# A change to a kernel

A Trainium2 kernel in raw Bass. Each change is traced through the code before it is run; then its result is given, and at the end why.

## The inputs

From the reference program:

~~~python
kernel_name = 'mk_gnn_preln_d2_gnn_r8_7b52c6'
~~~

The reference program's inputs, by name, type and shape:

~~~text
x: float32 [6250, 128]
src: int32 [100000]
dst: int32 [100000]
edge_attr_128: float32 [100000, 128]
L0_gnn_W1_nbr: float32 [128, 128]
L0_gnn_W1_root: float32 [128, 128]
L0_gnn_b1: float32 [128]
L0_gnn_W2_nbr: float32 [128, 128]
L0_gnn_W2_root: float32 [128, 128]
L0_gnn_b2: float32 [128]
L1_gnn_W: float32 [256, 384]
L1_gnn_b: float32 [256]
L1_gnn_gamma: float32 [256]
L1_gnn_beta: float32 [256]
~~~

## The kernel

This version passes the check below. Parts that the changes do not touch are left out, as marked.

~~~python
import concourse.bass as bass
from concourse import mybir
from contextlib import ExitStack
def build_gnn(nc, x, src_cols, dst_cols, src_rows, dst_rows, edge_t, w1n, w1r, w2n, w2r, b1, b2,
              wab, wc, lb, gamma_beta, out, edges):
    F32, BF16, I32, I16 = mybir.dt.float32, mybir.dt.bfloat16, mybir.dt.int32, mybir.dt.int16
    ALU = mybir.AluOpType
    ACT = mybir.ActivationFunctionType
    AX = mybir.AxisListType
    ds = bass.ds
    P = 128
    NP, F = x.shape
    NT = NP // P
    NB = 7
    NI = NT // NB
    GT = 4
    GE = GT * P
    NG = edge_t.shape[0]
    TILES = NG * GT
    E = edges
    SL = 4
    ITER = NG // SL
    H2 = 2 * F
# ... lines 24 to 33 stand in the diff
        def sb(name, shape, dt=F32):
            return ctx.enter_context(nc.sbuf_tensor(name, shape, dt))
        def dram(name, shape, dt=F32):
            return nc.dram_tensor(name, shape, dt).ap()
        def sem(name):
            return ctx.enter_context(nc.semaphore(name))
        h_tab = [dram("h0_tab", (NP, F)), dram("h1_tab", (NP, F))]
        p_tab = dram("p_tab", (NP, H2))
        z_tab = dram("z_tab", (NG, P, 2 * GE))
# ... lines 43 to 46 left out
        X = sb("X", [P, NT, F])
        H = sb("H", [P, NT, F])
        Q = sb("Q", [P, 3, NT, H2], BF16)
# ... lines 50 to 55 left out
        WAB = sb("WAB", [P, 2 * H2])
        WC = sb("WC", [P, H2])
        B1, B2 = sb("B1", [P, F]), sb("B2", [P, F])
        LB = sb("LB", [P, 2])
        GB = sb("GB", [P, 4])
        iota_i = sb("iota_i", [P, F], I32)
        iota = sb("iota", [P, F])
        upper = sb("upper", [P, F])
# ... lines 64 to 66 left out
        wneg = sb("wneg", [P, NT])
        wpos = sb("wpos", [P, NT])
        words = sb("words", [1, NG], I32)
        words2 = sb("words2", [1, NG], I32)
        inv_deg = sb("inv_deg", [P, NT])
        ones = sb("ones", [P, P])
        ones_bf = sb("ones_bf", [P, P], BF16)
        bn = sb("bn", [P, 24])
        ARENA = 11776
        arena = sb("arena", [P, ARENA])
        q_space = Q[:].rearrange("p a b c -> p (a b c)").bitcast(F32)
        def carve(space, at, *shape, dt=F32):
            n = 1
            for d in shape:
                n *= d
            w = n if dt in (F32, I32) else n // 2
            assert at + w <= space.shape[1], (at, w)
            v = space[:, at:at + w]
            if dt != F32:
                v = v.bitcast(dt)
            if len(shape) == 2:
                v = v.rearrange("p (a b) -> p a b", a=shape[0])
            elif len(shape) == 3:
                v = v.rearrange("p (a b c) -> p a b c", a=shape[0], b=shape[1])
            return v, at + w
        AGG, _ = carve(arena, 0, NT, F + 1)
# ... lines 93 to 107 left out
        group_at, a = carve(q_space, a, NG)
        rows, a = carve(q_space, a, SL * GT, F)
        onehot, a = carve(q_space, a, 2, GE)
        hs, a = carve(q_space, a, F)
        hst, a = carve(q_space, a, F)
        winhot, a = carve(q_space, a, WT, NT, dt=BF16)
        ranked, a = carve(q_space, a, WT * NT)
        rank, a = carve(q_space, a, WT)
        hist, a = carve(q_space, a, TILES)
# ... lines 117 to 135 stand in the diff
            return PS[:, ds(bank, 1), cols].rearrange("p a f -> p (a f)")
        def banks(n):
            return PS[:, n:n + 2, :].rearrange("p a b -> p (a b)")[:, 0:NB * F]
        def bc(ap, n):
            return ap.unsqueeze(2).to_broadcast([ap.shape[0], ap.shape[1], n])
        def rep(ap, n):
# ... lines 142 to 147 stand in the diff
            k.source, k.h_ready, k.stored = sem(f"{name}_source"), sem(f"{name}_h_ready"), sem(f"{name}_stored")
        def norm_sems(k, name):
            k.centred, k.squared = sem(f"{name}_centred"), sem(f"{name}_squared")
            k.squares_used = sem(f"{name}_squares_used")
            k.var, k.root = sem(f"{name}_var"), sem(f"{name}_root")
        in_idx, in_x, in_w = sem("in_idx"), ring("in_x", NI), sem("in_w")
# ... lines 154 to 166 left out
        for c in range(2):
            k = Sems()
            k.onehot_ready, k.sum_ready = sem(f"conv{c}_onehot_ready"), sem(f"conv{c}_sum_ready")
            k.sum_added = sem(f"conv{c}_sum_added")
# ... lines 171 to 184 left out
        pq.turned, pq.evicted, pq.product = sem("pq_turned"), sem("pq_evicted"), sem("pq_product")
        pq.p_ready, pq.p_stored = sem("pq_p_ready"), ring("pq_p_stored", 2)
        pq.part, pq.rest = ring("pq_part", 3), ring("pq_rest", 2)
        srt = Sems()
        srt.win_ready, srt.winhot_ready = sem("sort_win_ready"), sem("sort_winhot_ready")
        srt.hist_ready, srt.hist_taken = sem("sort_hist_ready"), sem("sort_hist_taken")
        srt.total_ready, srt.hist_turned = sem("sort_total_ready"), sem("sort_hist_turned")
        srt.hist_t_ready, srt.base_summed, srt.base_ready = (
            sem("sort_hist_t_ready"), sem("sort_base_summed"), sem("sort_base_ready"))
        srt.base_stored, srt.base_in = sem("sort_base_stored"), sem("sort_base_in")
        srt.passed_ready, srt.words_summed = sem("sort_passed_ready"), sem("sort_words_summed")
        srt.words_ready = sem("sort_words_ready")
        srt.ranked, srt.pos_ready = sem("sort_ranked"), sem("sort_pos_ready")
        p1 = Sems()
        p1.oht_ready, p1.oht_used, p1.z_ready = sem("pass1_oht_ready"), sem("pass1_oht_used"), sem("pass1_z_ready")
        p1.done, p1.stats_done = sem("pass1_done"), sem("pass1_stats_done")
        p1.edges_landed, p1.z_stored = ring("pass1_edges_landed", SL), ring("pass1_z_stored", SL)
        norm = Sems()
# ... lines 203 to 215 stand in the diff
        def stepper(eng, s, base=0):
            n = [0]
            def step(ins):
                n[0] += 1
                ins.then_inc(s, 1)
                eng.wait_ge(s, base + n[0])
            step.n = n
            return step
        def windows(eng, g, words=words):
            word = nc.values_load(words[0:1, ds(g, 1)], engines=(eng.engine,), min_val=0,
                                  max_val=64 * (NT - 1) + NT - 1,
                                  skip_runtime_bounds_check_because="src and dst lie in the padded nodes")
            return eng.snap(word // 64), eng.snap(word % 64 + 1)
        def window(w):
            return nc.s_assert_within(w, 0, NT - 1,
                                      skip_runtime_bounds_check_because="src and dst lie in the padded nodes")
        def tick(eng, reg):
            eng.reg_add(reg, reg, 1)
            return eng.snap(reg, min_val=1, max_val=NG * NT)
        def in_turn(eng, lag, body):
            lead = max(1, -(-lag // SL))
            for i in range(lead):
                for s in range(SL):
                    body(i, s)
            with eng.Fori(lead, ITER) as i:
                for s in range(SL):
# ... lines 242 to 247 stand in the diff
            if isinstance(i, int) and not 0 <= i < ITER:
                return None
            return i, s
        def rows_of(tab, i):
            return tab[ds(i * (NB * P), NB * P), :].rearrange("(j p) f -> p j f", p=P)
        def sorted_rows(g):
            return m_tab[ds(g * GE, GE), :].rearrange("(t p) f -> p t f", p=P)
        def columns(tab, g):
            return tab[:, ds(g * GT, GT)]
# ... lines 257 to 280 left out
        def _(sp):
# ... lines 282 to 316 left out
            def load_edges(g, s):
                sp.dma_start(ebuf[:, s, :], square(edge_t, g)).then_inc(p1.edges_landed[s], 16)
                sp.dma_start(d16[:, s, :], row16(dst16_tab, g)).then_inc(p1.edges_landed[s], 16)
# ... lines 320 to 323 left out
            def edges_in_z_out(i, s):
                g = i * SL + s
                if not (isinstance(i, int) and i == ITER - 1):
                    sp.wait_ge(p1.done, g + SL + 1)
                    load_edges(g + SL, s)
                sp.wait_ge(p1.z_ready, g + SL + 1)
                sp.dma_start(square(z_tab, g), zb[:, s, :]).then_inc(p1.z_stored[s], 16)
            with sp.Fori(0, ITER - 1) as i:
                for s in range(SL):
                    edges_in_z_out(i, s)
            for s in range(SL):
                edges_in_z_out(ITER - 1, s)
# ... lines 336 to 355 stand in the diff
                             ).then_inc(fin.out[i % 3], 16)
            all_stored(sp, fin.out)
        @block.gpsimd
        def _(pool):
            nc.gpsimd.iota(iota_i[:], pattern=[[1, F]], base=0, channel_multiplier=0).then_inc(iota_done, 1)
            nc.gpsimd.iota(win_i[:, 0, :], pattern=[[-P, NT]], base=0, channel_multiplier=0).then_inc(iota_done, 1)
            nc.gpsimd.iota(win_i[:, 1, :], pattern=[[P, NT]], base=0, channel_multiplier=1).then_inc(iota_done, 1)
            nc.gpsimd.iota(group_at_i, pattern=[[GE, NG]], base=0, channel_multiplier=0).then_inc(iota_done, 1)
            nc.gpsimd.memset(ones[:], 1.0)
            nc.gpsimd.memset(ones_bf[:], 1.0)
            nc.gpsimd.memset(AGG, 0.0).then_inc(agg_zeroed, 1)
            def gather_all(n, table, buf, width, freed, before):
                for g in range(NG):
                    s = g % SL
                    if g >= SL:
                        pool.wait_ge(freed, before + g - SL + 1)
                        pool.sem_inc(wait_done, 1)
# ... lines 373 to 379 left out
            gather_all(0, h_tab[0], rows, F, conv[0].group_done, 0)
            pool.wait_ge(node[0].h_ready, NI)
            nc.gpsimd.memset(AGG, 0.0).then_inc(agg_zeroed, 1)
            pool.wait_ge(node[0].stored, 16 * NI)
            gather_all(1, h_tab[1], rows, F, conv[1].group_done, 0)
            all_stored(pool, pq.p_stored)
# ... lines 386 to 404 stand in the diff
                for i in range(NI):
                    act.wait_ge(k.centred, i + 1)
                    if i >= 2:
                        act.wait_ge(k.squares_used, i - 1)
# ... lines 409 to 412 left out
            for c in range(2):
# ... lines 414 to 419 left out
                if c == 0:
                    act.sem_inc(srt.hist_taken, 1)
                with act.Fori(0, ITER) as i:
                    act.wait_ge(n.root_turned, i + 1)
                    act.sem_inc(wait_done, 1)
# ... lines 425 to 427 left out
                    nc.scalar.copy(hst, PS[:, 2, 0:F]).then_inc(n.root_lhs, 1)
# ... lines 429 to 463 left out
            def evict(i, s):
                g = i * SL + s
                act.wait_ge(p1.done, g + SL + 1)
                if not (isinstance(i, int) and i == 0):
                    act.wait_ge(p1.z_stored[s], i * 16)
                    act.wait_ge(p1.stats_done, g - SL + 1)
                for h in range(2):
                    ins = nc.scalar.activation(zb[:, s, h * GE:(h + 1) * GE], PS[:, 2 * s + h, :], ACT.Identity,
                                               bias=LB[:, h:h + 1])
                ins.then_inc(p1.z_ready, 1)
            all_stored(act, pq.p_stored)
            act.wait_ge(pq.part[2], CH)
            act.sem_inc(p1.z_ready, SL)
# ... lines 477 to 511 stand in the diff
            step = stepper(dve, chain)
            dve.wait_ge(iota_done, 4)
            step(v.tensor_copy(iota[:], iota_i[:]))
            step(v.tensor_copy(wneg[:], win_i[:, 0, :]))
            step(v.tensor_copy(wpos[:], win_i[:, 1, :]))
            step(v.tensor_scalar(ident[:], iota[:], wpos[:, 0:1], None, ALU.is_equal))
            step(v.tensor_copy(group_at, group_at_i))
            step(v.tensor_scalar(upper[:], iota[:], wpos[:, 0:1], None, ALU.is_gt))
            v.tensor_copy(upper_bf[:], upper[:]).then_inc(consts, 1)
# ... lines 521 to 528 left out
            def layer_norm(k, out_ready):
                step(v.tensor_scalar(stat[:, 1, :], stat[:, 0, :], -1.0 / F, None, ALU.mult))
                for i in range(NI + 1):
                    if i < NI:
                        t = slice(i * NB, (i + 1) * NB)
                        v.tensor_tensor(H[:, t, :], X[:, t, :], bc(stat[:, 1, t], F), ALU.add).then_inc(k.centred, 1)
# ... lines 535 to 560 left out
            def add_sums(k, n, w):
                dve.wait_ge(k.sum_ready, n)
                dve.wait_ge(k.sum_added, n)
                cols = slice(0, F + 1) if k is conv[0] else slice(0, F)
                a = AGG[:, ds(w, 1), cols].rearrange("p a b -> p (a b)")
                v.tensor_tensor(a, a, pair_sums((n + 1) % 2, cols), ALU.add).then_inc(k.sum_added, 1)
            def sum_by_window(k, g, pair, before):
                lo, hi = windows(dve, g)
                with dve.Fori(lo, hi) as w:
                    n, w = tick(dve, pair), window(w)
                    v.scalar_tensor_tensor(onehot[:, ds(n % 2, 1), :].rearrange("p a (t b) -> p (a t) b", b=P),
                                           bc(dst_f[:, ds(g * GT, GT)], P), wneg[:, ds(w, 1)],
                                           rep(iota[:], GT), ALU.add, ALU.is_equal).then_inc(k.onehot_ready, 1)
# ... lines 574 to 578 left out
            def place_by_rank(i):
                dve.wait_ge(srt.ranked, i + 1)
                at = dve.snap(i * 3)
                v.tensor_tensor(ranked.rearrange("p (h b) -> p h b", h=2), PS[:, 4:6, 0:WT * NT // 2],
                                winhot.rearrange("p (h a) b -> p h (a b)", h=2), ALU.mult).then_inc(srt_step, 1)
                dve.wait_ge(srt_step, at + 1)
                v.tensor_reduce(rank, ranked.rearrange("p (a b) -> p a b", b=NT), AX.X, ALU.add).then_inc(srt_step, 1)
                dve.wait_ge(srt_step, at + 2)
                v.tensor_copy(pos_i[:, ds(i * WT, WT)], rank).then_inc(srt_step, 1)
                dve.wait_ge(srt_step, at + 3)
# ... lines 589 to 608 stand in the diff
            dve.wait_ge(words_in, 16)
            dve.wait_ge(floats_ready, 1)
            step(v.tensor_scalar(pos_i[:], src_i[:], 7, None, ALU.logical_shift_right))
            v.tensor_copy(src_win, pos_i[:]).then_inc(srt.win_ready, 1)
            dve.wait_ge(srt.win_ready, 1)
            for c in range(2):
                k, n = conv[c], node[c]
                dve.wait_ge(agg_zeroed, c + 1)
                dve.sem_inc(k.sum_added, 1)
                pair, before = dve.alloc_register(f"dve_pair{c}"), dve.alloc_register(f"dve_before{c}")
                dve.reg_mov(pair, 0)
                dve.reg_mov(before, 0)
                v.memset(PS[:, 0, 0:F + 1], 0.0).then_inc(k.sum_ready, 1)
# ... lines 622 to 633 left out
                dve.wait_ge(k.sum_added, tick(dve, pair))
# ... lines 635 to 673 left out
            def onehot_by_window(i, s, pair):
                lo, hi = windows(dve, i * SL + s)
# ... lines 676 to 681 left out
            def count_z(g, s, valid=GE):
                dve.wait_ge(p1.z_ready, g + SL + 1)
                for h in range(2):
                    ins = v.bn_stats(stats[:, h, ds(g, 1), :].rearrange("p a b -> p (a b)"),
                                     zb[:, s, h * GE:h * GE + valid])
                ins.then_inc(p1.stats_done, 1)
            dve.wait_ge(pq.part[2], CH)
            all_stored(dve, pq.p_stored)
            pair = dve.alloc_register("dve_pair2")
            dve.reg_mov(pair, 0)
            def pass1(i, s):
                if back(i, s, 0):
                    onehot_by_window(i, s, pair)
                at = back(i, s, 1)
# ... lines 696 to 698 left out
                if s == SL - 1 and not (isinstance(i, int) and i == ITER):
                    x = X[:, ds(i, 1), :].rearrange("p a f -> p (a f)")
                    v.tensor_tensor(x, x, H[:, ds(i, 1), :].rearrange("p a f -> p (a f)"), ALU.add)
            in_turn(dve, 1, pass1)
            dve.wait_ge(p1.stats_done, NG)
            nst = stepper(dve, norm.step)
            for h in range(2):
                nst(v.bn_aggr(bn[:, 2 * h:2 * h + 2], stats[:, h].rearrange("p a b -> p (a b)")))
            mv = bn[:, 0:4].rearrange("p (h k) -> p k h", k=2)
            v.tensor_scalar(bn[:, 4:6], mv[:, 1, :], EPS, None, ALU.add).then_inc(norm.var, 1)
            dve.wait_ge(norm.root, 1)
# ... lines 710 to 773 stand in the diff
                    dve.wait_ge(fin.out[i % 3], 16 * (i // 3))
                v.tensor_tensor(outs[:, i % 3, :], banks(4 + i % 2 * 2), node_tiles(X, i), ALU.add
                                ).then_inc(fin.added, 1)
        @block.tensor
        def _(pe):
            mm, turn = nc.tensor.matmul, nc.tensor.transpose
# ... lines 780 to 783 left out
            def place(b, j):
                return PS[:, b + j // 4, (j % 4) * F:(j % 4 + 1) * F]
            for c in range(2):
                k, n = conv[c], node[c]
                pair = pe.alloc_register(f"pe_pair{c}")
                pe.reg_mov(pair, 0)
                wn, wr, b = (W1N, W1R, B1) if c == 0 else (W2N, W2R, B2)
                pe.sem_inc(n.root_turned, 1)
                if c == 1:
                    pe.wait_ge(srt.total_ready, 1)
# ... lines 794 to 811 stand in the diff
                       ).then_inc(srt.words_summed, 1)
                with pe.Fori(0, ITER) as i:
                    for s in range(SL):
                        lo, hi = windows(pe, i * SL + s)
                        pe.wait_ge(rows_landed[s], i * (16 * GT) + 16 * GT * (c * ITER + 1))
                        with pe.Fori(lo, hi):
                            m = tick(pe, pair)
                            pe.wait_ge(k.onehot_ready, m)
                            pe.wait_ge(k.sum_added, m)
                            hot = onehot[:, ds(m % 2, 1), :].rearrange("p a e -> p (a e)")
                            for t in range(GT):
                                ins = mm(pair_sums(m % 2, slice(0, F)), rows[:, s * GT + t, :],
                                         hot[:, t * P:(t + 1) * P], start=t == 0, stop=t == GT - 1,
                                         skip_group_check=True)
                            high = hot.bitcast(BF16).rearrange("p (e k) -> p e k", k=2)
                            for t in range(GT if c == 0 else 0):
                                ins = mm(pair_sums(m % 2, slice(F, F + 1)),
                                         high[:, t * P:(t + 1) * P, 1:2].rearrange("p e k -> p (e k)"),
                                         ones_bf[:, 0:1], start=t == 0, stop=t == GT - 1, skip_group_check=True)
                            ins.then_inc(k.sum_ready, 1)
                        mm(PS[:, 7, 0:1], ones_bf[:], ones_bf[:, 0:1], start=True, stop=True).then_inc(k.group_done, 1)
                        if s == 1:
                            pe.wait_ge(srt.winhot_ready, i + (1 + c * ITER))
                            if c == 0:
                                for t in range(WT):
                                    ins = mm(PS[0:NT, 5, t:t + 1], winhot[:, t, :], ones_bf[:, 0:1],
                                             start=True, stop=True)
                                ins.then_inc(srt.hist_ready, 1)
                            else:
                                pe.wait_ge(srt.base_in, i * 16 + 16)
                                for h in range(2):
# ... lines 843 to 845 left out
                                    ins = mm(PS[:, 4 + h, 0:cols], ones[0:1, :], brow[0:1, h * cols:(h + 1) * cols],
# ... lines 847 to 851 left out
                        elif s == 2:
                            pe.wait_ge(n.root_lhs, i + 1)
                            mm(PS[:, 3, 0:F], hst, wr[:], start=True, stop=False)
                            ins = mm(PS[:, 3, 0:F], ones[0:1, :], b[0:1, :], start=False, stop=c == 0)
                            if c == 1:
                                ins = mm(PS[:, 3, 0:F], ident[:], X[:, ds(i, 1), :].rearrange("p a f -> p (a f)"),
# ... lines 858 to 871 left out
            def turn_h(i):
# ... lines 873 to 875 left out
                for j in range(NB):
                    ins = turn(place(0, j), H[:, i * NB + j, :], ident[:])
                ins.then_inc(pq.turned, 1)
            turn_h(0)
            for c in range(CH):
# ... lines 881 to 886 left out
                for j in range(j0, j1):
                    bank = PS[:, 2 + 3 * (c % 2) + j - j0, :]
                    ins = mm(bank, ht[:, i % 2, j * F:(j + 1) * F], WAB[:], start=True, stop=True)
# ... lines 890 to 893 left out
            pair = pe.alloc_register("pe_pair2")
            pe.reg_mov(pair, 0)
            with pe.Fori(0, ITER) as i:
                for s in range(SL):
                    g = i * SL + s
                    lo, hi = windows(pe, g)
                    pe.wait_ge(p1.edges_landed[s], i * 32 + 32)
                    pe.wait_ge(p1.z_ready, g + 1)
                    for h in range(2):
                        mm(PS[:, 2 * s + h, :], WC[:, h * F:(h + 1) * F], ebuf[:, s, :], start=True, stop=False,
                           skip_group_check=True)
                    with pe.Fori(lo, hi) as w:
                        m, w = tick(pe, pair), window(w)
                        pe.wait_ge(p1.oht_ready, m)
                        hot = oht[:, ds(m % 2, 1), :].rearrange("p a e -> p (a e)")
                        for h in range(2):
                            for j in range(3):
                                part = Q[:, j, ds(w, 1), h * F:(h + 1) * F].rearrange("p a b -> p (a b)")
                                ins = mm(PS[:, 2 * s + h, :], part, hot, start=False, stop=False,
                                         skip_group_check=True)
                        ins.then_inc(p1.oht_used, 1)
                    pe.wait_ge(rows_landed[s], i * (16 * GT) + 16 * GT * (2 * ITER + 1))
                    for t in range(GT):
                        for h in range(2):
                            ins = mm(PS[:, 2 * s + h, t * P:(t + 1) * P],
# ... lines 919 to 949 stand in the diff
                    pe.wait_ge(fin.added, i - 1)
                for j in range(NB):
                    ins = turn(place(4 + i % 2 * 2, j), MSUM[:, i * NB + j, :], ident[:])
                ins.then_inc(fin.turned, 1)
def kernel(x, src, dst, edge_attr_128, L0_gnn_W1_nbr, L0_gnn_W1_root, L0_gnn_b1, L0_gnn_W2_nbr,
# ... lines 955 to 959 left out
    P, GE = 128, 512
    N, F = x.shape
    E = src.shape[0]
    NP = -(-N // P) * P
    NG = -(-E // GE)
# ... lines 965 to 970 left out
    sp, dp = padded(src, EP, N), padded(dst, EP, N)
# ... lines 972 to 991 left out
~~~

## The check

Each version is built for the chip and then run in the instruction-level simulator with its race detector on. The run must end, and the outputs must be finite and agree with the reference within bounds. A version can fail by a data race, a semaphore race, a deadlock, NaN or inf, wrong values, a read of memory that it has not written, or a refusal by the build. The simulator fills memory that was never written with NaN and refuses most reads of bytes that still belong to an earlier tile.

## Change 1, to the kernel above

~~~diff
--- before.py
+++ after.py
@@ -24,10 +24,24 @@
     MW = F + 4
     WT = 16
     KB = 112
+    BATCH = [(0, 4), (4, 7)]
+    NBT = len(BATCH)
+    BG = KB // GT
+    FIRST = (BATCH[0][1] - BATCH[0][0]) * BG
+    RZ = 8
+    DITER = NG // RZ
+    MR = 7
+    PER = 2 * MR
+    MID = 15
+    MIDS = FIRST // PER
+    OFF = [0, 2, 4, 6, 7, 9, 11, 13, PER]
+    LAST = NG - FIRST
+    SD = 4
     EPS = 1e-5
     SUBS = [(0, 3), (3, 5), (5, 7)]
     CH = len(SUBS) * NI
     assert NI * NB == NT and ITER * SL == NG and NG % 4 == 0 and NT == ITER
+    assert FIRST % PER == 0 and LAST % MR == 0 and MID * RZ >= FIRST + RZ and MID + MIDS < DITER
     HALF = NG // 2
     ctx = ExitStack()
     with ctx:
@@ -117,19 +131,19 @@
         brow, a = carve(q_space, a, WT * NT)
         hist_t, a = carve(q_space, a, TILES // KB * NT)
         base_s, a = carve(q_space, a, TILES // KB * NT)
-        total, a = carve(q_space, a, 4)
-        total_rep, a = carve(q_space, a, KB)
+        total, a = carve(q_space, a, 4, NBT)
+        total_rep, a = carve(q_space, a, NBT, KB)
         passed, a = carve(q_space, a, 2, NG)
         stat, a = carve(q_space, a, 6, NT)
         o_s, a = carve(q_space, a, 2, NB * F)
         src_win = stats[:].rearrange("p a b c -> p (a b c)")[:, 0:TILES]
-        zin, a = carve(q_space, 0, SL, 2 * GE)
-        soft, a = carve(q_space, a, SL, 2 * GE)
-        msg_t, a = carve(q_space, a, 2, GE)
-        mrow, a = carve(q_space, a, SL, GT, MW)
-        mrow_in, a = carve(q_space, a, SL, GT, MW)
-        shot, a = carve(q_space, a, 2, GE)
-        MSUM, _ = carve(arena, 0, NT, F)
+        zin, a = carve(q_space, 0, RZ, 2 * GE)
+        mrow, a = carve(q_space, a, RZ, GT, MW)
+        mrow_in, a = carve(q_space, a, MR, GT, MW)
+        shot, a = carve(q_space, a, SD, GE)
+        MSUM, a = carve(arena, 0, NT, F)
+        soft, a = carve(arena, a, RZ, GE)
+        msg_t, a = carve(arena, a, 2, GE)
         outs, _ = carve(q_space, 0, 3, NB * F)
         PS = ctx.enter_context(nc.psum_tensor("PS", [P, 8, 512], F32))
         def pair_sums(bank, cols):
@@ -142,6 +156,9 @@
             return ap.unsqueeze(1).to_broadcast([ap.shape[0], n, ap.shape[1]])
         class Sems:
             pass
+        class Mid:
+            def __init__(self, k):
+                self.k = k
         def ring(name, n):
             return [sem(f"{name}{k}") for k in range(n)]
         def table_sems(k, name):
@@ -203,13 +220,13 @@
         norm.step, norm.var, norm.root = sem("norm_step"), sem("norm_var"), sem("norm_root")
         norm.ready = sem("norm_ready")
         ms = Sems()
-        ms.z_in, ms.act_step, ms.dve_step = ring("msg_z_in", SL), sem("msg_act_step"), sem("msg_dve_step")
-        ms.abs_ready, ms.ln_ready, ms.gate_ready = sem("msg_abs_ready"), sem("msg_ln_ready"), sem("msg_gate_ready")
-        ms.soft_ready, ms.msg_t_ready, ms.turned = sem("msg_soft_ready"), sem("msg_t_ready"), sem("msg_turned")
+        ms.z_in, ms.act_step, ms.dve_step = ring("msg_z_in", RZ), sem("msg_act_step"), sem("msg_dve_step")
+        ms.abs_ready, ms.ln_ready, ms.soft_ready = sem("msg_abs_ready"), sem("msg_ln_ready"), sem("msg_soft_ready")
+        ms.msg_t_ready, ms.turned = sem("msg_t_ready"), sem("msg_turned")
         ms.row_ready, ms.scattered, ms.pads_zeroed = (
-            sem("msg_row_ready"), ring("msg_scattered", SL), sem("msg_pads_zeroed"))
+            sem("msg_row_ready"), ring("msg_scattered", RZ), sem("msg_pads_zeroed"))
         sg = Sems()
-        sg.row_in, sg.hot_ready, sg.sums_zeroed = ring("sum_row_in", SL), sem("sum_hot_ready"), sem("sum_zeroed")
+        sg.row_in, sg.hot_ready, sg.sums_zeroed = ring("sum_row_in", MR), sem("sum_hot_ready"), sem("sum_zeroed")
         sg.sum_ready, sg.sum_added, sg.summed = sem("sum_ready"), sem("sum_added"), sem("sum_summed")
         fin = Sems()
         fin.turned, fin.added, fin.out = sem("fin_turned"), sem("fin_added"), ring("fin_out", 3)
@@ -242,6 +259,43 @@
                     body(i, s)
             for n in range(lag):
                 body(ITER + n // SL, n % SL)
+        def in_eights(eng, lag, body):
+            for d in range(MID + 1):
+                if d in (0, MID):
+                    for s in range(RZ):
+                        body(d, s)
+                elif d == 1:
+                    with eng.Fori(1, MID) as i:
+                        for s in range(RZ):
+                            body(i, s)
+            with eng.Fori(1, MIDS - 1) as k:
+                for s in range(RZ):
+                    body(Mid(k), s)
+            for n in range((MID + MIDS - 1) * RZ, NG + lag):
+                body(n // RZ, n % RZ)
+        def back8(d, s, n):
+            m = -((s - n) // RZ)
+            s = s - n + m * RZ
+            if isinstance(d, int):
+                d -= m
+                return (d, s) if 0 <= d and d * RZ + s < NG else None
+            if isinstance(d, Mid):
+                return (Mid(d.k - m) if m else d), s
+            return (d - m if m else d), s
+        def group_of(d, s):
+            return (d.k + MID) * RZ + s if isinstance(d, Mid) else d * RZ + s
+        def eight_of(d):
+            return d.k + MID if isinstance(d, Mid) else d
+        def sorted_of(d, s):
+            if isinstance(d, int):
+                if not MID <= d < MID + MIDS:
+                    return []
+                k = d - MID
+            elif isinstance(d, Mid):
+                k = d.k
+            else:
+                return []
+            return [(k * PER + o, o % MR, k * 2 + o // MR) for o in range(OFF[s], OFF[s + 1])]
         def back(i, s, n):
             k = -((s - n) // SL)
             i, s = i - k if k else i, s - n + k * SL
@@ -336,20 +390,37 @@
             for s in range(SL):
                 sp.wait_ge(p1.z_stored[s], 16 * ITER)
             sp.wait_ge(p1.done, NG + SL)
-            with sp.Fori(0, ITER) as i:
-                for s in range(SL):
-                    g = i * SL + s
-                    sp.wait_ge(ms.soft_ready, g + 1)
+            def load_sorted(j, q):
+                sp.dma_start(mrow_in[:, q], sorted_rows(j)).then_inc(sg.row_in[q], 16)
+            def refill(d, s):
+                for j, q, u in sorted_of(d, s):
+                    if isinstance(j, int) and j == 0:
+                        for p in range(RZ):
+                            sp.wait_ge(ms.scattered[p], 16 * GT * (FIRST // RZ))
+                        for p in range(MR):
+                            load_sorted(p, p)
+                    if not (isinstance(j, int) and j + MR >= FIRST):
+                        sp.wait_ge(sg.summed, j + 1)
+                        load_sorted(j + MR, q)
+            def pass2(d, s):
+                at = back8(d, s, 0)
+                if at:
+                    g = group_of(*at)
+                    sp.wait_ge(ms.msg_t_ready, g + 1)
                     sp.dma_start(zin[:, s, :], square(z_tab, g)).then_inc(ms.z_in[s], 16)
-            for s in range(SL):
-                sp.wait_ge(ms.scattered[s], 16 * GT * ITER)
-            for s in range(SL):
-                sp.dma_start(mrow_in[:, s], sorted_rows(s)).then_inc(sg.row_in[s], 16)
-            with sp.Fori(0, ITER - 1) as i:
-                for s in range(SL):
-                    g = i * SL + s
-                    sp.wait_ge(sg.summed, g + 1)
-                    sp.dma_start(mrow_in[:, s], sorted_rows(g + SL)).then_inc(sg.row_in[s], 16)
+                at = back8(d, s, 3)
+                if at:
+                    refill(*at)
+            in_eights(sp, 3, pass2)
+            for s in range(RZ):
+                sp.wait_ge(ms.scattered[s], 16 * GT * len(range(s, NG, RZ)))
+            sp.wait_ge(sg.summed, FIRST)
+            for q in range(MR):
+                load_sorted(FIRST + q, q)
+            with sp.Fori(0, LAST // MR - 1) as t:
+                for q in range(MR):
+                    sp.wait_ge(sg.summed, t * MR + (FIRST + q + 1))
+                    load_sorted(t * MR + (FIRST + MR + q), q)
             for i in range(NI):
                 sp.wait_ge(fin.added, i + 1)
                 sp.dma_start(rows_of(out, i), outs[:, i % 3, :].rearrange("p (j f) -> p j f", f=F)
@@ -386,19 +457,18 @@
             gather_all(2, p_tab, prow, H2, p1.done, SL)
             pool.wait_ge(p1.done, NG + SL)
             nc.gpsimd.memset(mrow[:, :, :, F:MW].rearrange("p a b c -> p (a b) c"), 0.0).then_inc(ms.pads_zeroed, 1)
+            pool.wait_ge(p1.stats_done, NG)
+            for q in range(SL):
+                pool.wait_ge(p1.z_stored[q], 16 * ITER)
+            nc.gpsimd.memset(MSUM.rearrange("p a b -> p (a b)"), 0.0).then_inc(sg.sums_zeroed, 1)
             pool.wait_ge(srt.pos_ready, ITER)
             for g in range(NG):
-                s = g % SL
+                s = g % RZ
                 pool.wait_ge(ms.row_ready, g + 3)
                 for k in range(GT):
                     t = g * GT + k
                     nc.gpsimd.indirect_dma_start(m_tab, bass.IndirectOffsetOnAxis(pos_i[:, t:t + 1], 0),
                                                  mrow[:, s, k, :], None).then_inc(ms.scattered[s], 16)
-                if g == 0:
-                    pool.wait_ge(p1.stats_done, NG)
-                    for q in range(SL):
-                        pool.wait_ge(p1.z_stored[q], 16 * ITER)
-                    nc.gpsimd.memset(MSUM.rearrange("p a b -> p (a b)"), 0.0).then_inc(sg.sums_zeroed, 1)
         @block.scalar
         def _(act):
             def squares(k):
@@ -477,35 +547,53 @@
             in_turn(act, 0, evict)
             act.wait_ge(norm.var, 1)
             nc.scalar.activation(bn[:, 6:8], bn[:, 4:6], ACT.Sqrt).then_inc(norm.root, 1)
-            def softened(i, s):
-                g = i * SL + s
+            def gates(d, s):
+                act.wait_ge(ms.z_in[s], eight_of(d) * 16 + 16)
+                nc.scalar.activation(zin[:, s, 0:GE], zin[:, s, 0:GE], ACT.Sigmoid, bias=bn[:, 10:11], scale=bn[:, 8:9])
+            def size(d, s):
+                g = group_of(d, s)
+                act.wait_ge(ms.msg_t_ready, g + 1)
+                nc.scalar.activation(soft[:, s, :], zin[:, s, GE:2 * GE], ACT.Abs, bias=bn[:, 11:12], scale=bn[:, 9:10]
+                                     ).then_inc(ms.abs_ready, 1)
+            def small_power(d, s):
+                g = group_of(d, s)
                 act.wait_ge(ms.abs_ready, g + 1)
                 nc.scalar.activation(soft[:, s, :], soft[:, s, :], ACT.Exp, scale=-1.0).then_inc(ms.act_step, 1)
+            def logarithm(d, s):
+                g = group_of(d, s)
                 act.wait_ge(ms.act_step, g + 1)
                 nc.scalar.activation(soft[:, s, :], soft[:, s, :], ACT.Ln, bias=1.0).then_inc(ms.ln_ready, 1)
-            def gate(i, s):
-                g = i * SL + s
-                act.wait_ge(ms.soft_ready, g + SL + 1)
-                nc.scalar.activation(soft[:, s, 0:GE], soft[:, s, 0:GE], ACT.Exp, scale=-1.0
-                                     ).then_inc(ms.gate_ready, 1)
-            def take_rows(i, s):
-                g, q = i * SL + s, s % 2
+            def take_rows(d, s):
+                g, q = group_of(d, s), s % 2
                 act.wait_ge(ms.turned, g + 3)
-                if not (isinstance(i, int) and i == 0):
-                    act.wait_ge(ms.scattered[s], i * (16 * GT))
+                if not (isinstance(d, int) and d == 0):
+                    act.wait_ge(ms.scattered[s], eight_of(d) * (16 * GT))
                 nc.scalar.copy(mrow[:, s, :, 0:F], PS[:, 2 + q, :].rearrange("p (a b) -> p a b", b=F))
                 nc.scalar.copy(mrow[:, s, :, F:F + 1].rearrange("p a b -> p (a b)"), columns(src_f, g)
                                ).then_inc(ms.row_ready, 1)
-            def pass2(i, s):
-                for n, stage in ((0, softened), (1, gate), (3, take_rows)):
-                    at = back(i, s, n)
+            def four(d, s, stage):
+                for n in range(SL):
+                    at = back8(d, s + n, 0)
                     if at:
                         stage(*at)
-            nc.scalar.preload_act_table_set("natural_log_exp_and_others")
+            def pass2(d, s):
+                def rows(n):
+                    at = back8(d, s + n, SL)
+                    if at:
+                        take_rows(*at)
+                if s % SL == 0:
+                    four(d, s, gates)
+                    rows(0)
+                    four(d, s, size)
+                    rows(1)
+                    four(d, s, small_power)
+                    rows(2)
+                    four(d, s, logarithm)
+                    rows(3)
             act.wait_ge(norm.ready, 1)
             act.wait_ge(ms.pads_zeroed, 1)
             act.sem_inc(ms.row_ready, 2)
-            in_turn(act, 3, pass2)
+            in_eights(act, SL, pass2)
         @block.vector
         def _(dve):
             v = nc.vector
@@ -589,20 +677,27 @@
                 dve.sem_inc(srt.pos_ready, 1)
             def sort_tables():
                 dve.wait_ge(srt.hist_taken, ITER + 1)
-                step(v.tensor_reduce(total[0:NT, 0:1], hist[0:NT, :], AX.X, ALU.add))
-                v.tensor_scalar(total_rep[0:NT, :], ones[0:NT, 0:KB], total[0:NT, 0:1], None, ALU.mult
-                                ).then_inc(srt.total_ready, 1)
+                for b, (k0, k1) in enumerate(BATCH):
+                    step(v.tensor_reduce(total[0:NT, 0, b:b + 1], hist[0:NT, k0 * KB:k1 * KB], AX.X, ALU.add))
+                for b in range(NBT):
+                    ins = v.tensor_scalar(total_rep[0:NT, b, :], ones[0:NT, 0:KB], total[0:NT, 0, b:b + 1], None, ALU.mult)
+                ins.then_inc(srt.total_ready, 1)
                 dve.wait_ge(srt.hist_turned, 1)
                 v.tensor_copy(hist_t[0:KB, :], PS[0:KB, 4, 0:TILES // KB * NT]).then_inc(srt.hist_t_ready, 1)
-                step(v.tensor_copy(total[0:NT, 1:2], PS[0:NT, 6, 0:1]))
-                step(v.tensor_tensor(total[0:NT, 2:3], total[0:NT, 1:2], total[0:NT, 0:1], ALU.add))
-                step(v.tensor_scalar(total[0:NT, 3:4], total[0:NT, 1:2], 1.0 - GE, None, ALU.add))
-                step(v.tensor_scalar(passed[0:NT, 0, :], group_at[0:NT, :], total[0:NT, 2:3], 64.0, ALU.is_ge, ALU.mult))
-                step(v.tensor_scalar(passed[0:NT, 1, :], group_at[0:NT, :], total[0:NT, 3:4], None, ALU.is_ge))
+                step(v.tensor_copy(total[0:NT, 1, :], PS[0:NT, 6, 0:NBT]))
+                step(v.tensor_tensor(total[0:NT, 2, :], total[0:NT, 1, :], total[0:NT, 0, :], ALU.add))
+                step(v.tensor_scalar(total[0:NT, 3, :], total[0:NT, 1, :], 1.0 - GE, None, ALU.add))
+                for b, (k0, k1) in enumerate(BATCH):
+                    at, g = group_at[0:NT, 0:(k1 - k0) * BG], slice(k0 * BG, k1 * BG)
+                    step(v.tensor_scalar(passed[0:NT, 0, g], at, total[0:NT, 2, b:b + 1], 64.0, ALU.is_ge, ALU.mult))
+                    step(v.tensor_scalar(passed[0:NT, 1, g], at, total[0:NT, 3, b:b + 1], None, ALU.is_ge))
                 v.tensor_tensor(passed[0:NT, 0, :], passed[0:NT, 0, :], passed[0:NT, 1, :], ALU.add
                                 ).then_inc(srt.passed_ready, 1)
                 dve.wait_ge(srt.base_summed, 1)
-                v.tensor_copy(base_s[0:KB, :], PS[0:KB, 5, 0:TILES // KB * NT]).then_inc(srt.base_ready, 1)
+                for k0, k1 in BATCH:
+                    ins = v.tensor_scalar(base_s[0:KB, k0 * NT:k1 * NT], PS[0:KB, 5, k0 * NT:k1 * NT],
+                                          float(k0 * KB * P), None, ALU.add)
+                ins.then_inc(srt.base_ready, 1)
                 dve.wait_ge(srt.words_summed, 1)
                 v.tensor_scalar(words2[:], PS[0:1, 6, 0:NG], -1.0, None, ALU.add).then_inc(srt.words_ready, 1)
             dve.wait_ge(natural_stored, 32)
@@ -710,64 +805,68 @@
             inverse_root(nst, bn[:, 4:6], bn[:, 6:8], bn[:, 14:16], bn[:, 16:18])
             nst(v.tensor_tensor(bn[:, 8:10], bn[:, 14:16], GB[:, 0:2], ALU.mult))
             nst(v.tensor_tensor(bn[:, 18:20], mv[:, 0, :], bn[:, 8:10], ALU.mult))
-            nst(v.tensor_tensor(bn[:, 10:12], GB[:, 2:4], bn[:, 18:20], ALU.subtract))
-            nst(v.tensor_scalar(bn[:, 12:13], bn[:, 8:9], -1.0, None, ALU.mult))
-            v.tensor_scalar(bn[:, 13:14], bn[:, 10:11], -1.0, None, ALU.mult).then_inc(norm.ready, 1)
-            def take_z(i, s):
-                g = i * SL + s
-                dve.wait_ge(ms.z_in[s], i * 16 + 16)
-                if not (isinstance(i, int) and i == 0):
-                    dve.wait_ge(ms.gate_ready, g - SL + 1)
-                v.tensor_scalar(zin[:, s, 0:GE], zin[:, s, 0:GE], bn[:, 12:13], bn[:, 13:14], ALU.mult, ALU.add
-                                ).then_inc(ms.dve_step, 1)
-                v.tensor_scalar(zin[:, s, GE:2 * GE], zin[:, s, GE:2 * GE], bn[:, 9:10], bn[:, 11:12],
-                                ALU.mult, ALU.add).then_inc(ms.dve_step, 1)
-                dve.wait_ge(ms.dve_step, g * 2 + 2)
-                v.tensor_scalar(soft[:, s, :].bitcast(I32), zin[:, s, :].bitcast(I32), 0x7FFFFFFF, None,
-                                ALU.bitwise_and).then_inc(ms.abs_ready, 1)
-            def soften(i, s):
-                g = i * SL + s
-                dve.wait_ge(ms.ln_ready, g + 1)
-                v.scalar_tensor_tensor(soft[:, s, :], zin[:, s, :], 0.0, soft[:, s, :], ALU.max, ALU.add
-                                       ).then_inc(ms.soft_ready, 1)
-            def message(i, s):
-                g, q = i * SL + s, s % 2
-                dve.wait_ge(ms.gate_ready, g + 1)
-                dve.wait_ge(ms.turned, g + 1)
-                v.tensor_tensor(msg_t[:, q, :], soft[:, s, 0:GE], soft[:, s, GE:2 * GE], ALU.mult
-                                ).then_inc(ms.msg_t_ready, 1)
-            def pass2(i, s):
-                for n, stage in ((0, take_z), (1, soften), (2, message)):
-                    at = back(i, s, n)
-                    if at:
-                        stage(*at)
-            dve.wait_ge(norm.ready, 1)
-            dve.sem_inc(ms.soft_ready, SL)
-            in_turn(dve, 2, pass2)
-            pair, before = dve.alloc_register("dve_pair3"), dve.alloc_register("dve_before3")
+            v.tensor_tensor(bn[:, 10:12], GB[:, 2:4], bn[:, 18:20], ALU.subtract).then_inc(norm.ready, 1)
+            pair = dve.alloc_register("dve_pair3")
+            past = [dve.alloc_register(f"dve_before3_{k}") for k in range(SD - 1)]
             dve.reg_mov(pair, 0)
-            dve.reg_mov(before, 0)
+            for p in past:
+                dve.reg_mov(p, 0)
             def add_sum(n):
                 dve.wait_ge(sg.sum_ready, n)
                 dve.wait_ge(sg.sum_added, n)
-                a = MSUM[:, ds(dve.snap(before, min_val=0, max_val=NT - 1), 1), :].rearrange("p a b -> p (a b)")
-                v.tensor_tensor(a, a, pair_sums((n + 1) % 2, slice(0, F)), ALU.add).then_inc(sg.sum_added, 1)
+                at = dve.snap(past[-1], min_val=0, max_val=NT - 1)
+                a = MSUM[:, ds(at, 1), :].rearrange("p a b -> p (a b)")
+                v.tensor_tensor(a, a, PS[:, ds((n + 1) % SD + SD, 1), 0:F].rearrange("p a b -> p (a b)"), ALU.add
+                                ).then_inc(sg.sum_added, 1)
+                for k in range(SD - 2, 0, -1):
+                    dve.reg_mov(past[k], past[k - 1])
+            def sum_sorted(j, q, u):
+                lo, hi = windows(dve, j, words2)
+                dve.wait_ge(sg.row_in[q], u * 16 + 16)
+                src = mrow_in[:, q, :, F:F + 1].rearrange("p a b -> p (a b)")
+                with dve.Fori(lo, hi) as w:
+                    n, w = tick(dve, pair), window(w)
+                    v.scalar_tensor_tensor(shot[:, ds(n % SD, 1), :].rearrange("p a (t b) -> p (a t) b", b=P),
+                                           bc(src, P), wneg[:, ds(w, 1)], rep(iota[:], GT),
+                                           ALU.add, ALU.is_equal).then_inc(sg.hot_ready, 1)
+                    add_sum(n)
+                    dve.reg_mov(past[0], w)
+            def scale_z(d, s):
+                g = group_of(d, s)
+                dve.wait_ge(ms.abs_ready, g + 1)
+                v.tensor_scalar(zin[:, s, GE:2 * GE], zin[:, s, GE:2 * GE], bn[:, 9:10], bn[:, 11:12],
+                                ALU.mult, ALU.add).then_inc(ms.dve_step, 1)
+            def soften(d, s):
+                g = group_of(d, s)
+                dve.wait_ge(ms.ln_ready, g + 1)
+                dve.wait_ge(ms.dve_step, g + 1)
+                v.scalar_tensor_tensor(soft[:, s, :], zin[:, s, GE:2 * GE], 0.0, soft[:, s, :], ALU.max, ALU.add
+                                       ).then_inc(ms.soft_ready, 1)
+            def message(d, s):
+                g, q = group_of(d, s), s % 2
+                dve.wait_ge(ms.soft_ready, g + 1)
+                dve.wait_ge(ms.turned, g + 1)
+                v.tensor_tensor(msg_t[:, q, :], zin[:, s, 0:GE], soft[:, s, :], ALU.mult).then_inc(ms.msg_t_ready, 1)
+            def pass2(d, s):
+                for n, stage in ((0, scale_z), (1, soften), (2, message)):
+                    at = back8(d, s, n)
+                    if at:
+                        stage(*at)
+                if back8(d, s, 0):
+                    for j, q, u in sorted_of(d, s):
+                        sum_sorted(j, q, u)
+            dve.wait_ge(norm.ready, 1)
+            dve.sem_inc(ms.msg_t_ready, RZ)
+            for k in range(1, SD):
+                v.memset(PS[:, SD + (k + 1) % SD, 0:F], 0.0).then_inc(sg.sum_ready, 1)
             dve.wait_ge(sg.sums_zeroed, 1)
             dve.sem_inc(sg.sum_added, 1)
-            v.memset(PS[:, 0, 0:F], 0.0).then_inc(sg.sum_ready, 1)
-            with dve.Fori(0, ITER) as i:
-                for s in range(SL):
-                    lo, hi = windows(dve, i * SL + s, words2)
-                    dve.wait_ge(sg.row_in[s], i * 16 + 16)
-                    src = mrow_in[:, s, :, F:F + 1].rearrange("p a b -> p (a b)")
-                    with dve.Fori(lo, hi) as w:
-                        n, w = tick(dve, pair), window(w)
-                        v.scalar_tensor_tensor(shot[:, ds(n % 2, 1), :].rearrange("p a (t b) -> p (a t) b", b=P),
-                                               bc(src, P), wneg[:, ds(w, 1)], rep(iota[:], GT),
-                                               ALU.add, ALU.is_equal).then_inc(sg.hot_ready, 1)
-                        add_sum(n)
-                        dve.reg_mov(before, w)
-            add_sum(tick(dve, pair))
+            in_eights(dve, 2, pass2)
+            with dve.Fori(0, LAST // MR) as t:
+                for q in range(MR):
+                    sum_sorted(t * MR + (FIRST + q), q, t + 2 * MIDS)
+            for k in range(SD - 1):
+                add_sum(tick(dve, pair))
             for i in range(NI):
                 dve.wait_ge(fin.turned, i + 1)
                 if i >= 3:
@@ -794,18 +893,20 @@
                     blocks = TILES // KB
                     for blk in range(blocks):
                         turn(PS[0:KB, 4, blk * NT:(blk + 1) * NT], hist[0:NT, blk * KB:(blk + 1) * KB], ident[0:NT, 0:NT])
-                    mm(PS[0:NT, 6, 0:1], upper[0:NT, 0:NT], total[0:NT, 0:1], start=True, stop=True
+                    mm(PS[0:NT, 6, 0:NBT], upper[0:NT, 0:NT], total[0:NT, 0, :], start=True, stop=True
                        ).then_inc(srt.hist_turned, 1)
                     pe.wait_ge(srt.hist_t_ready, 1)
-                    mm(PS[0:KB, 5, 0:blocks * NT].rearrange("p (k w) -> p k w", w=NT), total_rep[0:NT, :],
-                       rep(upper[0:NT, 0:NT], blocks), start=True, stop=False, skip_group_check=True)
-                    mm(PS[0:KB, 5, 0:blocks * NT], upper[0:KB, 0:KB], hist_t[0:KB, :], start=False, stop=False,
+                    mm(PS[0:KB, 5, 0:blocks * NT], upper[0:KB, 0:KB], hist_t[0:KB, :], start=True, stop=False,
                        skip_group_check=True)
-                    for blk in range(blocks - 1):
-                        rest = blocks - 1 - blk
-                        ins = mm(PS[0:KB, 5, (blk + 1) * NT:blocks * NT].rearrange("p (k w) -> p k w", w=NT),
-                                 ones[0:KB, 0:KB], rep(hist_t[0:KB, blk * NT:(blk + 1) * NT], rest),
-                                 start=False, stop=rest == 1, skip_group_check=True)
+                    for bt, (k0, k1) in enumerate(BATCH):
+                        ins = mm(PS[0:KB, 5, k0 * NT:k1 * NT].rearrange("p (k w) -> p k w", w=NT),
+                                 total_rep[0:NT, bt, :], rep(upper[0:NT, 0:NT], k1 - k0), start=False, stop=False,
+                                 skip_group_check=True)
+                        for blk in range(k0, k1 - 1):
+                            rest = k1 - 1 - blk
+                            ins = mm(PS[0:KB, 5, (blk + 1) * NT:k1 * NT].rearrange("p (k w) -> p k w", w=NT),
+                                     ones[0:KB, 0:KB], rep(hist_t[0:KB, blk * NT:(blk + 1) * NT], rest),
+                                     start=False, stop=bt == NBT - 1 and rest == 1, skip_group_check=True)
                     ins.then_inc(srt.base_summed, 1)
                     pe.wait_ge(srt.passed_ready, 1)
                     mm(PS[0:1, 6, 0:NG], ones[0:NT, 0:1], passed[0:NT, 0, :], start=True, stop=True
@@ -919,31 +1020,42 @@
                                      prow[:, s * GT + t, h * F:(h + 1) * F], ident[:], start=False, stop=t == GT - 1,
                                      skip_group_check=True)
                     ins.then_inc(p1.done, 1)
-            def turn_msg(i, s):
-                g, q = i * SL + s, s % 2
-                pe.wait_ge(ms.msg_t_ready, g + 1)
+            pair = pe.alloc_register("pe_pair3")
+            pe.reg_mov(pair, 0)
+            def sum_sorted(j, q):
+                lo, hi = windows(pe, j, words2)
+                with pe.Fori(lo, hi):
+                    m = tick(pe, pair)
+                    pe.wait_ge(sg.hot_ready, m)
+                    pe.wait_ge(sg.sum_added, m)
+                    for t in range(GT):
+                        hot = shot[:, ds(m % SD, 1), t * P:(t + 1) * P].rearrange("p a e -> p (a e)")
+                        ins = mm(PS[:, ds(m % SD + SD, 1), 0:F].rearrange("p a b -> p (a b)"), mrow_in[:, q, t, 0:F],
+                                 hot, start=t == 0, stop=t == GT - 1)
+                    ins.then_inc(sg.sum_ready, 1)
+                mm(PS[:, 0, 0:1], ones_bf[:], ones_bf[:, 0:1], start=True, stop=True).then_inc(sg.summed, 1)
+            def turn_msg(d, s):
+                g, q = group_of(d, s), s % 2
+                pe.wait_ge(ms.msg_t_ready, g + (RZ + 1))
                 pe.wait_ge(ms.row_ready, g + 1)
                 for t in range(GT):
                     ins = turn(PS[:, 2 + q, t * P:(t + 1) * P], msg_t[:, q, t * P:(t + 1) * P], ident[:])
                 ins.then_inc(ms.turned, 1)
+            def pass2(d, s):
+                at = back8(d, s, 2)
+                if at:
+                    turn_msg(*at)
+                if back8(d, s, 0):
+                    for j, q, u in sorted_of(d, s):
+                        sum_sorted(j, q)
             pe.wait_ge(norm.ready, 1)
             pe.sem_inc(ms.turned, 2)
-            in_turn(pe, 0, turn_msg)
-            pair = pe.alloc_register("pe_pair3")
-            pe.reg_mov(pair, 0)
-            with pe.Fori(0, ITER) as i:
-                for s in range(SL):
-                    lo, hi = windows(pe, i * SL + s, words2)
-                    with pe.Fori(lo, hi):
-                        m = tick(pe, pair)
-                        pe.wait_ge(sg.hot_ready, m)
-                        pe.wait_ge(sg.sum_added, m)
-                        for t in range(GT):
-                            hot = shot[:, ds(m % 2, 1), t * P:(t + 1) * P].rearrange("p a e -> p (a e)")
-                            ins = mm(pair_sums(m % 2, slice(0, F)), mrow_in[:, s, t, 0:F], hot,
-                                     start=t == 0, stop=t == GT - 1)
-                        ins.then_inc(sg.sum_ready, 1)
-                    mm(PS[:, 7, 0:1], ones_bf[:], ones_bf[:, 0:1], start=True, stop=True).then_inc(sg.summed, 1)
+            in_eights(pe, 2, pass2)
+            with pe.Fori(0, LAST // MR) as t:
+                for q in range(MR):
+                    sum_sorted(t * MR + (FIRST + q), q)
+            for k in range(SD - 1):
+                tick(pe, pair)
             pe.wait_ge(sg.sum_added, pe.snap(tick(pe, pair) + 1))
             for i in range(NI):
                 if i >= 2:
~~~

### Trace

1. The diff, hunk by hunk.
 - Constants: BATCH, RZ=8, MR=7, SD=4, MID, MIDS, OFF, asserts.
 - q_space and arena: `total`, `total_rep` grow; zin, mrow, mrow_in, shot resized; soft and msg_t move to the arena.
 - Class Mid; semaphore rings z_in and scattered become 8, row_in 7; gate_ready goes.
 - `in_eights`, `back8`, `sorted_of` schedule.
 - SP: z loads interleaved with sorted-row loads.
 - Pool: MSUM zeroed before the scatters.
 - ACT: Sigmoid, Abs, Exp, Ln in fours; preload removed.
 - DVE and PE sort tables, per batch (banks 4, 5, 6).
 - DVE pass 2 and sums, with a lag of three, banks 4 to 7.
 - PE: sums and turns interleaved; three more ticks before the old final wait.

2. Sizes. BATCH ends at block 7, so TILES = 7·112 = 784, NG = 196, ITER = NT = 49, NI = 7. FIRST = 112, LAST = 84, MIDS = 8, DITER = 24. Asserts: 112%14=0, 84%7=0, 120≥120, 23<24. All hold. With F=128, q_space has 3·49·256/2 = 18816 words; zin 8192, mrow to 12416, mrow_in to 16112, shot to 18160. Arena: MSUM 6272, soft to 10368, msg_t to 11392 of 11776. They fit. The sort-time carve grows by 116 words from a start that is left out.

3. Does `in_eights` cover each group once? It runs d=0, 1..14, 15, then Mid 1..6 (16..21), then n from 176 (d=22) to NG+lag. Yes. With lag 3, Mid(1), s=0 gives Mid(0), s=5, where `sorted_of` gives o≥9; d=23, s=0 gives d=22, still below MID+MIDS. OFF deals out 14 groups per eight. Closed.

4. Sort values. The batch loop covers hist columns 0:448 and 448:784. The first matmul into bank 5 has start=True over all 343 columns and all KB partitions; the rest accumulate. Batch 2 gets `float(k0 * KB * P)` = 57344 = 112·512 added, which is where `sorted_rows(112)` begins. `passed` uses group_at from 0 within each batch. `total_ready` rides the last of two DVE writes, and that queue is strict FIFO. Consistent.

5. Do new buffers race with pass 1 data? SP waits all p1.z_stored and p1.done before loading zin; ACT's size follows gates, which wait z_in, so soft is written after zb has been stored. norm.ready follows stats_done NG. Pool waits p1.done, stats_done and z_stored before zeroing MSUM. Closed as far as the printed carves show.

6. Slots in pass 2. The seed of 8 on msg_t_ready makes load g wait for message g−8, the last reader of zin[s] and soft[s]. scale_z waits abs_ready, so ACT has read the half it overwrites. soften waits dve_step and ln_ready; message waits soft_ready, and ACT's gates precede ln in its FIFO. take_rows waits scattered[s] ≥ 64·d, so counts of successive scatters on one slot never mix. SP's `16 * GT * (FIRST // RZ)` = 896 is the 14 groups of each slot below 112. Closed.

7. Can the interleaving lock up? SP at body 123 issues z 123 and then waits for scatters to 111; row 111 is in ACT's batch 112..115, already loaded. A refill at SP body n waits for sums of body n−3; DVE body n−3 needs ACT's four at most up to z(n), issued first. j−7 lies exactly four bodies before j, so its refill comes at SP body(j)−1. ACT's rows(3) for b−1 needs PE body b+1 and soften(b), and logarithm(b) stands before it. PE's turn(b−2) needs row b−4, rows(0). No cycle in the main run.

8. The sum ring. Memsets fill banks 6, 7, 4; tick n=1 reads (2%4)+4 = 6, n=2 reads 7, n=3 reads 4, while sum 1 goes to bank 5. Tick n thus adds sum n−3. DVE waits sum_ready ≥ n, which with three seeds means n−3 real sums. PE sum m waits sum_added ≥ m: seed plus m−1 adds, and tick m−1 read bank m's previous content. shot n%4 was last used by sum n−4, already waited for at tick n−1. `past` shifts so that past[2] at tick n is the window of tick n−3. Closed.

9. The end of the sums. Let N be the total window trips. DVE: one `dve.sem_inc(sg.sum_added, 1)`, N increments in the loops, and `for k in range(SD - 1): add_sum(tick(dve, pair))` gives 3. Total 1 + N + 3 = N+4. The last drain's wait, sum_ready ≥ N+3, is met by 3 memsets and N sums, so DVE completes this.
 PE: `pair` starts at 0 and reaches N. `for k in range(SD - 1): tick(pe, pair)` makes N+3. The untouched `pe.wait_ge(sg.sum_added, pe.snap(tick(pe, pair) + 1))` ticks again to N+4 and adds 1, so it waits for N+5.

10. Does anything supply the missing increment? Before the change: DVE gave 1 + N + 1 = N+2, PE waited (N+1)+1 = N+2; the same formula balances there. With three drains the threshold must be N+4, but the new loop yields three ticks on top of the one in the wait. `tick` is `reg_add` plus `snap`, so each call raises the register even with its result unused. sum_added is incremented only in `add_sum` and by the one seed. The value stays at N+4.

11. What follows: PE never reaches `turn(place(4 ...), MSUM...)`, fin.turned stays 0, DVE waits `fin.turned, i + 1` for ever, and SP waits fin.added. The Trainium skill's page on hangs lists an unsatisfiable semaphore wait as a kernel-level cause.

12. Other places. The sorted reads of m_tab overlap in time with scatters of batch 2, but their rows start at 57344 while reads are below it; by actual address they are disjoint. Bank 0 takes the `summed` matmul and nothing reads it. Sigmoid, Abs, Exp and Ln sit in several table sets; the ScalarE page says loads are normally placed by the back end. z half order matches the old gate and softplus halves.

13. Weighing: the overlapping m_tab access is only a possible complaint of the race detector. The final PE wait, one above the most that sum_added can hold, is certain on every schedule and independent of data. The forecast is a hang at the end of the sums.

Verdict before the run: it deadlocks (chance of passing: 4 in 100).

### Result

The version deadlocked.

~~~text
DeadlockException: Deadlock detected!
simulate(): machine quiescent with 43 timeline(s) still parked — deadlock:
  core 0 I-17980: parked on SemWait { wait: SyncWait { sync_type: semaphore, id: 242, ant_name: Some("fin_turned"), wait_mode: sem_ge_imm, wait_value: Some(1), wait_reg: None }, receive_overhead_ns: 7 }
  core 0 I-23018: parked on SemWait { wait: SyncWait { sync_type: semaphore, id: 240, ant_name: Some("sum_added"), wait_mode: sem_ge_reg, wait_value: None, wait_reg: Some("PE_tmp_23015") }, receive_overhead_ns: 29 }
[cut]
~~~

## Trying a fix

Step 9 found it: I-23018 is the PE wait on `sum_added` against register PE_tmp_23015, N+5 against N+4, and I-17980 is DVE parked on `fin_turned` for 1. The message is cut. The repair must give PE only SD - 2 extra ticks, since the wait ticks itself.

~~~diff
--- before.py
+++ after.py
@@ -1055,5 +1055,5 @@
                 for q in range(MR):
                     sum_sorted(t * MR + (FIRST + q), q)
-            for k in range(SD - 1):
+            for k in range(SD - 2):
                 tick(pe, pair)
             pe.wait_ge(sg.sum_added, pe.snap(tick(pe, pair) + 1))
~~~

Two ticks bring `pair` to N+2, the one in the wait to N+3, and the added 1 gives N+4, which the seed, N adds and three drains supply. All reads of banks 4 to 7 are then over before the final transposes. The parked waits suggest that the sums themselves ran. What stays untested is the tail and the values, chiefly the sort offsets per batch and the reuse of `outs` over `zin`; both look sound in the printed lines. Chance of passing: 88 in 100.

The patched version passed the check.

The run confirms the count: PE's final wait is met, the tail completes and the outputs agree with the reference; the patched version was not run on a chip. The patch cures the fault, because the wait still demands the seed and every add, the three drains included. It gives up no overlap and no part of the change. The printed lines show no other place to mend. The sort and schedule hunks were not tested alone.

## Why change 1 failed

The deciding rule is the code's own arithmetic: a final wait may ask for no more than seed, loop adds and drains supply. Before the change one drain matched the one tick inside the wait's expression, so both sides came to N+2. A chip would hang too (not run): the Trainium skill's page on hangs names unsatisfiable semaphore waits.

The trace in hindsight. Steps 9 and 10 decided it, and both hold: the increments were summed against the threshold, with the old balance recounted beside them. Step 11 named the wait on `fin.turned` that the message also prints. The patched version changes only this tick count, so in the simulator its pass also clears the schedule doubts of steps 3 and 7, the lag of three in step 8 and the overlapping `m_tab` accesses of step 12; that says nothing of the chip. Step 5 rested on the carve of `zb`, which is left out, and the sort-time carve of step 2 starts at a left-out offset.

To carry over. When a software pipeline over a semaphore is deepened, add up every increment, seed and drain on the producer, and compare it with the final wait's threshold, counting the tick hidden inside that wait's own expression.
